# A change to a kernel

A Trainium2 kernel in raw Bass. Each change is traced through the code before it is run; then its result is given, and at the end why.

## The inputs

The reference program's inputs, by name, type and shape:

~~~text
x: float32 [2, 1024, 256]
ctx_1024: float32 [2, 64, 256]
mask_BxSxS2_ik1: int32 [2, 1024, 64]
L0_xattn_Wq: float32 [256, 256]
L0_xattn_bq: float32 [256]
L0_xattn_Wk: float32 [256, 256]
L0_xattn_bk: float32 [256]
L0_xattn_Wv: float32 [256, 256]
L0_xattn_bv: float32 [256]
L0_xattn_Wo: float32 [256, 256]
L0_xattn_bo: float32 [256]
L0_ffn_P_w: float32 [64, 256]
L0_ffn_U1: float32 [12, 64]
L0_ffn_U2: float32 [12, 64]
L0_ffn_U3: float32 [12, 64]
L0_ffn_W1: float32 [12, 256, 256]
L0_ffn_W2: float32 [12, 256, 256]
L0_ffn_b2: float32 [12, 256]
~~~

## The kernel

This version passes the check below. Parts that the changes do not touch are left out, as marked.

~~~python
from contextlib import ExitStack
import concourse.bass as bass
from concourse import mybir
ALU = mybir.AluOpType
ACT = mybir.ActivationFunctionType
AX_X = mybir.AxisListType.X
F32 = mybir.dt.float32
F32R = mybir.dt.float32r
BF16 = mybir.dt.bfloat16
I32 = mybir.dt.int32
U32 = mybir.dt.uint32
P = 128
# ... lines 13 to 15 left out
TOP_K = 3
def xattn_ffn_kernel(nc: bass.Bass, x, mask, ctx_t, wq_t, bq, wk_t, bk, wv_t, bv, wo_t, bo,
                     p_w, u_t, w1_t, w2_t, b2, out):
    BATCH, SEQ, D = x.shape
# ... lines 20 to 22 left out
    C = D // P
    TPB = SEQ // P
    T = BATCH * TPB
    EXPERTS = w1_t.shape[1]
    PAIRS = EXPERTS // 2
    ROUTES = 3 * EXPERTS
# ... lines 29 to 31 left out
    CHUNKS = 2 * PAIRS
    RING = 3
    SCALE = float(DK) ** -0.5
    assert 2 * KEYS == P and C == 2 and EXPERTS % 2 == 0 and CHUNKS == T - 4
# ... lines 36 to 41 stand in the diff
    assert REGION % P == 0 and (REGION // P) * EXPERTS <= 256
    def slot1(t):
        return t if t <= S else 2 * t - S - 1
# ... lines 45 to 47 left out
    HALF = P // 2
    KBD = 7
    V_SET = KBD + 2 * BATCH
    SETUP = V_SET + 2
    ROW = 32
    SUMS = EXPERTS + 1
# ... lines 54 to 61 stand in the diff
        def sem(name):
            return ctx.enter_context(nc.semaphore(name))
        x_all = sb("x_all", [P, T, D])
# ... lines 65 to 75 left out
        u_sb = sb("u_sb", [p_w.shape[0], ROUTES])
        b2_sb = sb("b2_sb", [3 * ROW, D])
        stage = sb("stage", [P, RING, C, 2 * D])
        ident = sb("ident", [P, P])
# ... lines 80 to 144 left out
        before = sb("before", [P, P], BF16)
        ones_b = sb("ones_b", [P, P], BF16)
        picked = sb("picked", [P, EXPERTS], BF16)
        taken = sb("taken", [P, EXPERTS], BF16)
        at_rank = sb("at_rank", [P, EXPERTS, TOP_K])
        h_rows = nc.dram_tensor("h_rows", (ZERO_ROW + P, D), F32)
        y_rows = nc.dram_tensor("y_rows", (BLOCKS * P, D), F32)
# ... lines 152 to 154 left out
        w_all = per_tile[:, base:base + T * 3 * TOP_K].bitcast(F32).rearrange("p (t r k) -> p t r k", t=T, r=3)
        base += T * 3 * TOP_K
        h_row = per_tile[:, base:base + S * TOP_K].rearrange("p (t k) -> p t k", t=S)
        base += S * TOP_K
        y_row = per_tile[:, base:base + S * TOP_K].rearrange("p (t k) -> p t k", t=S)
        flat = lambda w: w[:, :, :].rearrange("p c n -> p (c n)")
        prob_f, prob_tf, s_df, stage_f = flat(prob), flat(prob_t), flat(s_d), stage[:, :, :, :].rearrange("p r c n -> p (r c n)")
        quarter = lambda w, i: w[:, i * D:(i + 1) * D]
# ... lines 163 to 169 stand in the diff
        bt_l = [quarter(kbd_lf, i).rearrange("p (c t) -> p c t", c=C) for i in range(HT)]
        w2_h, w2_l = (w[:, PAIRS:CHUNKS, :, :].rearrange("p n c o -> p (n c o)") for w in (w_h, w_l))
        zero_rows = wo_sb[:, 0, :]
        consts = flat(wv_sb)
        region_of, marks, w_step = (consts[:, i * 16:i * 16 + EXPERTS] for i in range(3))
        lane, lane_row = consts[:, 48:49], consts[:, 49:50]
        row_end, row_count, blocks_of, block_end, region_left, ended = (
# ... lines 177 to 189 stand in the diff
        banks = ctx.enter_context(nc.psum_tensor("banks", [P, 8, 512], F32))
        ps_s = banks[:, 0:2, :].rearrange("p b (h k) -> p (b h) k", k=KEYS)
        ps_pt = banks[:, 2:4, :].rearrange("p b n -> p (b n)").rearrange("p (j t) -> p j t", t=P)
        ps_v = banks[:, 4, 0:HP * 2 * VW]
        ps_x = banks[:, 5, 0:D].rearrange("p (c t) -> p c t", c=C)
        ps_a = banks[:, 6, 0:D].rearrange("p (c t) -> p c t", c=C)
        ps_o = banks[:, 6, 0:D]
        ps_q = banks[:, 7, 0:D].rearrange("p (c t) -> p c t", c=C)
        ps_o_last = banks[:, 7, P:P + D]
        ps_g = banks[:, 6, 0:C * ROUTES].rearrange("p (c r) -> p c r", c=C)
        ps_t = banks[:, 5, 0:D].rearrange("p (c t) -> p c t", c=C)
        ps_c3 = banks[0:3 * ROW, 7, 0:P]
# ... lines 202 to 208 stand in the diff
                                 .to_broadcast([P, 2 * C, HPG, KEYS]),
                                 head_in[:, :].unsqueeze(1).unsqueeze(3).to_broadcast([P, 2 * C, HPG, KEYS]),
                                 ALU.mult).then_inc(signal, 1)
        def place_low_keys(engine, b, signal):
            engine.tensor_tensor(kbd_l[:, b, :, :, :],
# ... lines 214 to 216 left out
        def mask_keys(engine, b, signal):
            engine.wait_ge(mask_in[b], 16)
            engine.tensor_scalar(mask_bias[:, b * TPB:(b + 1) * TPB, :], mask_all[:, b * TPB:(b + 1) * TPB, :],
# ... lines 220 to 260 left out
        xf_copied, xf_hi, xf_lo = sem("xf_copied"), sem("xf_hi"), sem("xf_lo")
# ... lines 262 to 264 left out
        z_copied = sem("z_copied")
        shift2_ready = sem("shift2_ready")
        rank_consts = sem("rank_consts")
        sel_set, rank_done, rank_used, row_set, taken_set = (
# ... lines 269 to 282 stand in the diff
        pair_done = sem("pair_done")
        acc = sem("acc")
# ... lines 285 to 294 left out
        def _(sp):
            sp.dma_start(wk_sb[:, :, :], rows(wk_t)).then_inc(k_in, 16)
            sp.dma_start(x_all[:, 0:1, :], x_dram[0][:, 0:1, :]).then_inc(x_in[0], 16)
            sp.dma_start(wq_sb[:, :, :], rows(wq_t)).then_inc(q_in, 16)
            sp.dma_start(x_all[:, 1:2, :], x_dram[0][:, 1:2, :]).then_inc(x_in[1], 16)
            sp.dma_start(mask_all[:, 0:TPB, :], mask_dram[0]).then_inc(mask_in[0], 16)
            sp.dma_start(wv_sb[:, :, :], rows(wv_t)).then_inc(v_in, 16)
            sp.dma_start(bv_sb[:, :], bv.partition_broadcast(P)).then_inc(bv_in, 16)
            sp.dma_start(bo_sb[:, :], bo.partition_broadcast(P)).then_inc(bo_in, 16)
            sp.dma_start(x_all[:, 2:TPB, :], x_dram[0][:, 2:TPB, :]).then_inc(x_in[2], 16)
            sp.dma_start(wo_sb[:, :, :], rows(wo_t)).then_inc(o_in, 16)
            sp.dma_start(pw_sb[:, :], p_w).then_inc(ffn_in, 16)
            sp.dma_start(u_sb[:, :], u_t).then_inc(ffn_in, 16)
            for i in range(3):
                sp.dma_start(b2_sb[i * ROW:i * ROW + EXPERTS, :], b2).then_inc(ffn_in, 16)
            sp.dma_start(mask_all[:, TPB:T, :], mask_dram[1]).then_inc(mask_in[1], 16)
            sp.dma_start(x_all[:, TPB:T, :], x_dram[1]).then_inc(x_in[3], 16)
            for n in range(CHUNKS):
                layer, pair = n // PAIRS, n % PAIRS
                if n >= RING:
# ... lines 315 to 331 stand in the diff
            for i in range(ZEROS):
                sp.wait_ge(tails_set[i], 16 * EXPERTS // ZEROS + (16 if i == 0 else 0))
# ... lines 334 to 347 stand in the diff
                store(t)
            sp.wait_ge(stored, 16 * T)
        @block.gpsimd
        def _(pool):
            pool.memset(ident[:, :], 0.0).then_inc(consts_set, 1)
# ... lines 353 to 360 left out
            pool.affine_select(out=ident[:, :], in_=ident[:, :], compare_op=ALU.not_equal, fill=1.0, base=0,
# ... lines 362 to 368 left out
            pool.tensor_tensor(head_in[:, :], head_of[:, 0:HPG], head_of[:, HPG:HPC], ALU.add).then_inc(consts_set, 1)
# ... lines 370 to 376 left out
            def inverse_deviation(t):
                pool.wait_ge(stats_ready, t + 1)
                pool.tensor_tensor(var_eps[:, :], mean_var[:, 1:2], eps[:, :], ALU.add).then_inc(var_ready, 1)
                pool.wait_ge(var_ready, t + 1)
                pool.tensor_tensor(rstd[:, :], var_eps[:, :], minus_half[:, :], ALU.pow).then_inc(rstd_ready, 1)
            def inverse_deviation2(t):
                pool.wait_ge(stats2_ready, t + 1)
                pool.tensor_tensor(var_eps2[:, :], mean_var2[:, 1:2], eps[:, :], ALU.add).then_inc(var2_ready, 1)
                pool.wait_ge(var2_ready, t + 1)
                if t >= 2:
                    pool.wait_ge(xf_ready, t)
                pool.tensor_tensor(rstd2[:, :], var_eps2[:, :], minus_half[:, :], ALU.pow).then_inc(rstd2_ready, 1)
                if t >= 2:
                    pool.wait_ge(rstd2_ready, t + 1)
                    pool.tensor_scalar(shift2[:, :], mean_var2[:, 0:1], rstd2[:, 0:1], -1.0,
                                       ALU.mult, ALU.mult).then_inc(shift2_ready, 1)
            def add_output_bias(t):
                pool.wait_ge(xn_ready, t + 1)
                pool.tensor_tensor(x_all[:, t, :], x_all[:, t, :], bo_sb[:, :], ALU.add).then_inc(xb_ready, 1)
# ... lines 396 to 399 left out
            def rank_constants():
                pool.memset(ones_b[:, :], 1.0).then_inc(rank_consts, 1)
                pool.wait_ge(rank_consts, 1)
                pool.affine_select(out=before[:, :], in_=ones_b[:, :], compare_op=ALU.is_gt, fill=0.0, base=0,
                                   pattern=[[1, P]], channel_multiplier=-1).then_inc(rank_consts, 1)
                pool.iota(taken[:, :], pattern=[[REGION // P, EXPERTS]], base=0, channel_multiplier=0,
                          allow_small_or_imprecise_dtypes=True).then_inc(rank_consts, 1)
                pool.wait_ge(setup_dve, SETUP)
                pool.iota(region_of, pattern=[[REGION, EXPERTS]], base=0, channel_multiplier=0,
# ... lines 409 to 412 left out
                          allow_small_or_imprecise_dtypes=True).then_inc(rank_consts, 1)
                pool.iota(lane_row, pattern=[[1, 1]], base=0, channel_multiplier=P,
# ... lines 415 to 420 stand in the diff
            def attention(t):
                inverse_deviation(t)
# ... lines 423 to 469 left out
            def send_h(t):
                pool.wait_ge(row_set, t + 1)
                pool.wait_ge(h_weighed, TOP_K * (t + 1))
# ... lines 473 to 514 stand in the diff
            act.dma_start(ctx_sb[:, :, :], rows(ctx_t)).then_inc(ctx_in, 16)
            act.dma_start(bk_sb[:, :], bk).then_inc(ctx_in, 16)
            act.dma_start(bq_sb[:, :], bq).then_inc(bq_in, 16)
            def copy_xt(t):
# ... lines 519 to 521 left out
                nc.scalar.activation(xn_t[:, :, :], ps_x, ACT.Copy).then_inc(xt_copied, 1)
            def q_high(t):
# ... lines 524 to 533 left out
                for group in range(2):
                    r = slice(group * HALF, (group + 1) * HALF)
                    nc.scalar.activation(q_hl[r, :, group, :], q[r, :, :], ACT.Copy).then_inc(q_hi, 1)
                nc.scalar.activation(q_h[:, :, :], q[:, :, :], ACT.Copy).then_inc(q_full, 1)
# ... lines 538 to 542 left out
            def copy_pt(t):
                if later(t, 1):
                    act.wait_ge(pv_done, t)
                for half in range(2):
                    act.wait_ge(pt_done, 2 * t + half + 1)
                    j = half * HP // 2
                    nc.scalar.activation(prob_t[:, j:j + HP // 2, :], ps_pt[:, j:j + HP // 2, :],
                                         ACT.Copy).then_inc(pt_copied, 1)
            def a_high(t):
# ... lines 552 to 554 left out
                nc.scalar.activation(a_h[:, :, :], ps_a, ACT.Copy).then_inc(a_hi, 1)
            def copy_xf(t):
# ... lines 557 to 559 left out
                nc.scalar.activation(xf_t[:, :, :], ps_t, ACT.Copy).then_inc(xf_copied, 1)
                nc.scalar.activation(xf_buffers(t)[0][:, :, :], ps_t, ACT.Copy).then_inc(xf_hi, 1)
            def copy_z(t):
# ... lines 563 to 565 left out
                nc.scalar.activation(z_sb[:, :, :].rearrange("p r e -> p (r e)"), ps_z, ACT.Copy).then_inc(z_copied, 1)
            act.wait_ge(consts_set, 8)
            nc.scalar.activation(ident_b[:, :], ident[:, :], ACT.Copy).then_inc(ident_b_set, 1)
            copy_xt(0)
            act.wait_ge(setup_dve, 3)
            for half in range(2):
                nc.scalar.activation(kt_hh[half * HALF:(half + 1) * HALF, :, 0, :].bitcast(F32R),
                                     kt[0:HALF, :, :], ACT.Copy).then_inc(kt_hh_set, 1)
# ... lines 574 to 580 left out
            nc.scalar.activation(wo_h[:, :, :], wo_sb[:, :, :], ACT.Copy).then_inc(wo_hi, 1)
            act.wait_ge(ffn_in, 80)
            act.wait_ge(consts_set, 12)
            for i in range(3):
                r = slice(i * ROW, i * ROW + EXPERTS)
                nc.scalar.activation(b2_hhl[r, :], b2_sb[r, :], ACT.Copy).then_inc(b2_hi, 1)
# ... lines 587 to 595 left out
            def split_weights(g, r):
                act.wait_ge(w_in[r], g * 16 + 16)
                nc.scalar.activation(w_h[:, g * RING + r, :, :], stage[:, r, :, :], ACT.Copy).then_inc(w_hi, 1)
# ... lines 599 to 620 left out
            def h_high(t):
                act.wait_ge(ht_done, t - S + 1)
                nc.scalar.activation(h_buffers(t)[0][:, :, :], ps_t, ACT.Copy).then_inc(h_hi, 1)
            def copy_c3t(t):
                act.wait_ge(c3t_done, t + 1)
                nc.scalar.activation(c3_t[:, :], ps_c3, ACT.Copy).then_inc(c3t_copied, 1)
            def gelu(t):
# ... lines 628 to 630 left out
                elif t > 0:
                    act.wait_ge(h_weighed, TOP_K * t)
                nc.scalar.activation(h[:, :], h_in[:, :], ACT.Gelu).then_inc(h_ready, 1)
            def weigh_h(t):
                act.wait_ge(h_ready, t + 1)
                if t >= 2:
                    act.wait_ge(h_sent[t % 2], 16 * TOP_K * (t // 2))
# ... lines 638 to 640 left out
            def first_pair(t):
                act.wait_ge(route, ROUTE_STEPS * (t + 1))
                act.wait_ge(acc, SUMS * slot1(t))
                act.wait_ge(pair_done, PAIRS * slot1(t) + 1)
# ... lines 645 to 647 left out
            def normalise2(t):
                act.wait_ge(xft_done, t)
                act.wait_ge(shift2_ready, t - 1)
                nc.scalar.activation(xf[:, :], x_all[:, t, :], ACT.Identity, bias=shift2[:, 0:1],
# ... lines 652 to 661 left out
            def block_high(j):
                act.wait_ge(block_t, j + 1)
                if j >= HT:
                    act.wait_ge(block_done, j - HT + 1)
                nc.scalar.activation(bt_h[j % HT], banks[:, j % HT, 0:D].rearrange("p (c t) -> p c t", c=C),
# ... lines 667 to 675 stand in the diff
            for j in range(BLOCKS):
                if j + 2 < BLOCKS:
# ... lines 678 to 681 left out
            def experts(t, ahead=True):
                first_pair(t + 1)
                if ahead:
                    normalise2(t + 2)
                h_high(t)
                copy_c3t(t)
                gelu(t + 1)
                if ahead:
                    copy_xf(t + 2)
                    copy_z(t + 2)
            experts(S)
# ... lines 693 to 697 left out
        def _(dve):
            def statistics(t, parts, dst, done, ready, waited):
                dve.bn_stats(parts[:, :], x_all[:, t, :]).then_inc(done, 1)
# ... lines 701 to 705 left out
            def stats2(t):
                if t >= 3:
                    dve.wait_ge(shift2_ready, t - 2)
                statistics(t, bn2, mean_var2, bn2_done, stats2_ready, waited2)
# ... lines 710 to 721 left out
            def q_low(t):
# ... lines 723 to 725 left out
                for group in range(2):
                    r = slice(group * HALF, (group + 1) * HALF)
                    other = slice((1 - group) * HALF, (2 - group) * HALF)
# ... lines 729 to 731 left out
            def max_scores(t):
                dve.wait_ge(s_done, t + 1)
                dve.tensor_reduce(s_max[:, :], ps_s, AX_X, ALU.max).then_inc(s_maxed, 1)
# ... lines 735 to 755 left out
            def add_attention(t):
# ... lines 757 to 759 left out
                dve.tensor_tensor(x_all[:, t, :], o, x_all[:, t, :], ALU.add).then_inc(x2_ready, 1)
# ... lines 761 to 770 left out
            for c in range(C):
                dve.tensor_scalar(kt[:, c, :], banks[:, 0, c * P:(c + 1) * P], bk_sb[:, c:c + 1], SCALE,
                                  ALU.add, ALU.mult).then_inc(setup_dve, 1)
# ... lines 774 to 788 left out
            def add_value_bias(b):
                dve.wait_ge(v_done, b + 1)
                for side in range(2):
# ... lines 792 to 794 left out
                    dve.tensor_tensor(v_ext[r, b, :, side * VW:side * VW + DK], v, bias,
                                      ALU.add).then_inc(setup_dve, 1)
# ... lines 797 to 834 left out
            def xf_low(t):
# ... lines 836 to 838 left out
                dve.tensor_tensor(low[:, :, :], ps_t, high[:, :, :].bitcast(F32), ALU.subtract).then_inc(xf_lo, 1)
# ... lines 840 to 843 left out
            def find_top(t):
                n = ROUTE_STEPS * t
                dve.wait_ge(z_copied, t + 1)
# ... lines 847 to 852 left out
                dve.tensor_tensor(top_d[:, :, :], top[:, :, 0:TOP_K],
                                  top[:, :, 0:1].to_broadcast([P, 3, TOP_K]), ALU.subtract).then_inc(route, 1)
                for r in range(3):
                    dve.max_index(top_i[:, r, :], top[:, r, :], z_sb[:, r, :]).then_inc(route, 1)
            def combine_weights(t):
# ... lines 858 to 865 left out
                dve.tensor_reduce(e_sum[:, :], e, AX_X, ALU.add).then_inc(route, 1)
# ... lines 867 to 872 left out
                if t < S:
                    if t > 0:
                        dve.wait_ge(rank_done, t)
                    with nc.allow_low_precision(reason="zeros and ones"):
                        dve.tensor_reduce(picked[:, :], at_e[:, 1, :, :], AX_X, ALU.add).then_inc(sel_set, 1)
# ... lines 878 to 882 left out
                dve.tensor_reduce(c_all[:, t, :, :], w_at_e[:, :, :, :], AX_X, ALU.add).then_inc(route, 1)
            def rows_of(t):
                dve.wait_ge(rank_done, t + 1)
                dve.tensor_tensor(at_rank[:, :, :], at_e[:, 1, :, :],
                                  ps_rank.unsqueeze(2).to_broadcast([P, EXPERTS, TOP_K]), ALU.mult).then_inc(rank_used, 1)
                if t < S - 1:
                    with nc.allow_low_precision(reason="whole numbers up to 256"):
                        dve.tensor_tensor(taken[:, :], taken[:, :], picked[:, :], ALU.add).then_inc(taken_set, 1)
                dve.wait_ge(rank_used, t + 1)
                with nc.allow_low_precision(reason="whole numbers, as integers"):
                    dve.tensor_reduce(h_row[:, t, :], at_rank[:, :, :].rearrange("p e k -> p k e"), AX_X,
                                      ALU.add).then_inc(row_set, 1)
            def sum_pair(slot, pair, weights, sums, added):
                dve.wait_ge(pair_done, PAIRS * slot + pair + 1)
                for e in (2 * pair, 2 * pair + 1):
# ... lines 898 to 904 left out
                    dve.scalar_tensor_tensor(out=sums[e % 2][:, :], in0=product, scalar=weights[:, e:e + 1],
                                             in1=sums[e % 2][:, :], op0=ALU.mult, op1=ALU.add).then_inc(acc, 1)
            def last_sum(slot, sums, dst):
                dve.wait_ge(acc, SUMS * slot + EXPERTS)
                dve.tensor_tensor(dst, sums[0][:, :], sums[1][:, :], ALU.add).then_inc(acc, 1)
            def layer1_pairs(t, pairs, last=True):
                for pair in pairs:
                    if pair == 0:
                        dve.wait_ge(route, ROUTE_STEPS * (t + 1))
                    if pair == 0 and later(t, 1):
                        dve.wait_ge(h_ready, t)
                    sum_pair(slot1(t), pair, c_all[:, t, 0, :], sum1, 0)
                    if pair == PAIRS - 1 and last:
                        last_sum(slot1(t), sum1, h_in[:, :])
            def start_layer2(t):
# ... lines 920 to 922 left out
                dve.tensor_tensor(sum2[0][:, :], ps_y, x_all[:, t, :], ALU.add).then_inc(y_added, 1)
                dve.wait_ge(y_added, t + 1)
            def layer2_pairs(t, pairs):
                for pair in pairs:
                    sum_pair(slot2(t), pair, c_all[:, t, 1, :], sum2, 1)
                    if pair == PAIRS - 1:
                        last_sum(slot2(t), sum2, x_all[:, t, :])
# ... lines 930 to 945 left out
            layer1_pairs(0, range(0, 2))
# ... lines 947 to 949 left out
            layer1_pairs(0, range(2, 3))
            a_low(T - 1)
            layer1_pairs(0, range(3, PAIRS - 1))
            xf_low(1)
            add_attention(T - 1)
            layer1_pairs(0, range(PAIRS - 1, PAIRS))
            stats2(2)
# ... lines 957 to 970 stand in the diff
                dve.tensor_tensor(square, row_count.unsqueeze(2).to_broadcast([P, EXPERTS, EXPERTS]),
                                  marks.unsqueeze(1).to_broadcast([P, EXPERTS, EXPERTS]), ALU.is_gt).then_inc(table, 1)
                dve.wait_ge(table, 4)
                dve.tensor_reduce(blocks_of, square, AX_X, ALU.add).then_inc(table, 1)
                dve.wait_ge(table, 5)
                dve.tensor_tensor(square, up_to, blocks_of.unsqueeze(1).to_broadcast([P, EXPERTS, EXPERTS]),
                                  ALU.mult).then_inc(table, 1)
                dve.tensor_scalar(region_left, blocks_of, float(-P), float(REGION), ALU.mult, ALU.add).then_inc(table, 1)
                dve.wait_ge(table, 6)
                dve.tensor_reduce(block_end, square, AX_X, ALU.add).then_inc(table, 1)
                dve.wait_ge(table, 8)
                dve.tensor_scalar(ended, block_end, lane, None, ALU.is_le).then_inc(table, 1)
                dve.wait_ge(table, 9)
                dve.tensor_tensor(ended_left, ended, region_left, ALU.mult).then_inc(table, 1)
                dve.tensor_tensor(ended_w, ended, w_step, ALU.mult).then_inc(table, 1)
# ... lines 986 to 995 stand in the diff
                    dve.tensor_tensor(past, h_row.rearrange("p t k -> p (t k)").unsqueeze(2)
                                      .to_broadcast([P, n_row, EXPERTS - 1]),
                                      region_of[:, 1:EXPERTS].unsqueeze(1).to_broadcast([P, n_row, EXPERTS - 1]),
                                      ALU.is_ge).then_inc(y_step, 1)
                if step == 1:
                    dve.wait_ge(y_step, 1)
                    dve.wait_ge(table, 7)
                    dve.tensor_tensor(past, past, region_left[:, 0:EXPERTS - 1].unsqueeze(1)
                                      .to_broadcast([P, n_row, EXPERTS - 1]), ALU.mult).then_inc(y_step, 1)
                if step == 2:
                    dve.wait_ge(y_step, 2)
                    dve.tensor_reduce(y_shift, past, AX_X, ALU.add).then_inc(y_step, 1)
                if step == 3:
                    dve.wait_ge(y_step, 3)
# ... lines 1010 to 1031 stand in the diff
                                  bt_h[j % HT].bitcast(F32), ALU.subtract).then_inc(block_lo, 1)
            def add_bias(t):
                dve.wait_ge(y_done, t + 1)
                dve.tensor_tensor(x_all[:, t, :], ps_y, x_all[:, t, :], ALU.add).then_inc(y_added, 1)
            for j in range(BLOCKS):
# ... lines 1037 to 1039 left out
                if j == 5:
                    combine_weights(S + 1)
                if 6 <= j < 10:
# ... lines 1043 to 1054 stand in the diff
                    xf_low(t + 2)
                layer2_pairs(t, range(1, 4))
                if ahead:
# ... lines 1058 to 1071 stand in the diff
                (lh, ll), (rh, rl) = left, right
                terms = [(c, a, b) for c in range(C) for a, b in ((lh, rh), (ll, rh), (lh, rl))]
                for i, (c, a, b) in enumerate(terms):
                    ins = pe.matmul(dst, a(c), b(c), start=(i == 0), stop=(i == len(terms) - 1))
                return ins
            def whole(w):
                return lambda c: w[:, c, :]
            def keys_project(m):
                for c in range(C):
                    ins = pe.matmul(banks[:, 0, m * P:(m + 1) * P], wk_sb[:, c, m * P:(m + 1) * P],
                                    ctx_sb[:, c, :], start=(c == 0), stop=(c == C - 1))
                ins.then_inc(kt_done, 1)
            def values_project(b):
                pe.wait_ge(v_in, 16)
                pe.wait_ge(setup_dve, 1)
                for c in range(C):
                    ins = pe.matmul(banks[:, 2 + b, 0:D], ctx_dup[:, c, b, :, :].rearrange("p s k -> p (s k)"),
# ... lines 1089 to 1144 left out
            def transpose_a(t):
# ... lines 1146 to 1150 left out
                for c in range(C):
                    ins = pe.transpose(ps_a[:, c, :], a_n[:, c * P:(c + 1) * P], ident[:, :])
                ins.then_inc(at_done, 1)
            def output_project(t):
# ... lines 1155 to 1158 left out
                split_product(o, (whole(a_h), whole(a_l)), (whole(wo_h), whole(wo_l))).then_inc(o_done, 1)
            def transpose_xf(t):
                pe.wait_ge(xf_ready, t + 1)
                if t == 0:
# ... lines 1163 to 1170 stand in the diff
                    ins = pe.transpose(ps_t[:, c, :], xf[:, c * P:(c + 1) * P], ident[:, :])
                ins.then_inc(xft_done, 1)
            def logits(t):
                pe.wait_ge(xf_copied, t + 1)
                if t == 1:
# ... lines 1176 to 1183 stand in the diff
                    ins = pe.matmul(ps_z, xf_t[:, c, :], router_w[:, c, :], start=(c == 0), stop=(c == C - 1))
                ins.then_inc(z_done, 1)
            def transpose_h(t):
                pe.wait_ge(h_ready, t + 1)
                pe.wait_ge(xf_lo, min(t + 2, T))
                for c in range(C):
                    ins = pe.transpose(ps_t[:, c, :], h[:, c * P:(c + 1) * P], ident[:, :])
                ins.then_inc(ht_done, 1)
            def transpose_c3(t):
                pe.wait_ge(c3_lo, t + 1)
                if t > 0:
                    pe.wait_ge(y_added, t)
                pe.wait_ge(z_copied, min(max(t, S) + 2, T))
                pe.transpose(ps_c3, c3_hlh[:, :, :].rearrange("p k r -> p (k r)"), ident[:, :]).then_inc(c3t_done, 1)
# ... lines 1198 to 1200 left out
            def expert_pairs(slot, pairs, left, layer):
                for pair in pairs:
                    if slot > 0:
                        pe.wait_ge(acc, SUMS * slot - SUMS + 2 * pair + 2)
                    n = layer * PAIRS + pair
                    split_product(banks[:, BANK[pair], :], left,
                                  (lambda c: w_h[:, n, c, :], lambda c: w_l[:, n, c, :])).then_inc(pair_done, 1)
            def xf_parts(t):
                return [whole(part) for part in xf_buffers(t)]
# ... lines 1210 to 1216 stand in the diff
                else:
                    pe.wait_ge(rank_consts, 10)
                pe.matmul(ps_rank, before[:, :], picked[:, :], start=True, stop=False)
# ... lines 1220 to 1227 stand in the diff
            keys_project(1)
            pe.wait_ge(consts_set, 8)
            transpose_x(0)
# ... lines 1231 to 1276 left out
            pe.wait_ge(w_split, PAIRS)
            pe.wait_ge(s_ready, T)
            pe.wait_ge(xf_lo, 1)
# ... lines 1280 to 1289 left out
            expert_pairs(0, range(5, PAIRS), xf_parts(0), 0)
            output_project(T - 1)
            logits(1)
            rank(0)
            pe.wait_ge(w_split, CHUNKS)
            for t in range(1, S + 1):
                pe.wait_ge(xf_lo, t + 1)
# ... lines 1297 to 1308 stand in the diff
                    pe.wait_ge(acc, SUMS * S + 2 * j + 2)
                else:
                    pe.wait_ge(block_lo, j - HT + 1)
                for c in range(C):
                    ins = pe.transpose(banks[:, j % HT, c * P:(c + 1) * P], h_in_block[j % LOADS][:, c * P:(c + 1) * P],
# ... lines 1314 to 1320 stand in the diff
                else:
                    pe.wait_ge(block_out, j - HT + 1)
# ... lines 1323 to 1332 stand in the diff
                if j % 3 == 2 and 1 <= j // 3 <= S:
                    expert_bias(j // 3 - 1)
                if j % 3 == 1 and 1 <= j // 3 <= S:
                    transpose_c3(j // 3 - 1)
            pe.wait_ge(block_lo, BLOCKS)
            def experts(t, ahead=True):
                pe.wait_ge(xf_lo, t + 2)
                expert_pairs(slot1(t + 1), range(0, 3), xf_parts(t + 1), 0)
                transpose_h(t)
                transpose_c3(t)
                if t == S:
                    pe.wait_ge(block_out, BLOCKS)
                expert_pairs(slot1(t + 1), range(3, PAIRS), xf_parts(t + 1), 0)
                expert_bias(t)
                pe.wait_ge(h_lo, t - S + 1)
                if ahead:
                    transpose_xf(t + 2)
                expert_pairs(slot2(t), range(0, 3), h_parts(t), 1)
                if ahead:
                    logits(t + 2)
                else:
                    transpose_h(t + 1)
                    transpose_c3(t + 1)
                expert_pairs(slot2(t), range(3, PAIRS), h_parts(t), 1)
# ... lines 1357 to 1397 left out
~~~

## The check

Each version is built for the chip and then run in the instruction-level simulator with its race detector on. The run must end, and the outputs must be finite and agree with the reference within bounds. A version can fail by a data race, a semaphore race, a deadlock, NaN or inf, wrong values, a read of memory that it has not written, or a refusal by the build. The simulator fills memory that was never written with NaN and refuses most reads of bytes that still belong to an earlier tile.

## Change 1, to the kernel above

~~~diff
--- before.py
+++ after.py
@@ -36,6 +36,7 @@
     def later(t, n):
         return not isinstance(t, int) or t >= n
     S = 12
+    FETCH_ORDER = [(g + i, k) for g in range(0, S, 2) for k in range(TOP_K) for i in range(2)]
     REGION = (S + 1) * P
     ZERO_ROW = EXPERTS * REGION
     BLOCKS = (S * P * TOP_K + EXPERTS * (P - 1) + EXPERTS - TOP_K) // P
@@ -54,8 +55,9 @@
     BANK = (0, 1, 2, 3, 4, 6)
     ROUTE_TOP, ROUTE_EXP, ROUTE_INDEX, ROUTE_STEPS = 3, 4, 7, 13
     LOADS, STORES, HT, Y_BANK = 8, 4, 3, (3, 4, 6)
+    FETCHES, BATCH_REGS = 12, 24
     ZEROS = 4
-    TABLE = 14
+    TABLE = 15
     with ExitStack() as ctx:
         def sb(name, shape, dt=F32):
             return ctx.enter_context(nc.sbuf_tensor(name, shape, dt))
@@ -163,7 +165,8 @@
         h_w = [[quarter(prob_tf, 0), quarter(prob_tf, 1), quarter(prob_tf, 2)],
                [quarter(prob_tf, 3), quarter(s_df, 2), quarter(s_df, 3)]]
         h_in_block = [quarter(stage_f, i) for i in range(LOADS)]
-        y_block = [quarter(prob_f, i) for i in range(STORES)]
+        y_pair = [w[:, i * 2 * D:(i + 1) * 2 * D] for w, i in ((prob_f, 0), (prob_f, 1), (stage_f, 4), (stage_f, 5))]
+        y_fetched = [quarter(stage_f, i) for i in range(FETCHES)]
         kbd_hf = kbd_hh[:, :, :, :, :, :].rearrange("p b c g h k -> p (b c g h k)")
         kbd_lf = kbd_l[:, :, :, :, :].rearrange("p b c h k -> p (b c h k)")
         bt_h = [quarter(kbd_hf, i).rearrange("p (c t) -> p c t", c=C) for i in range(HT)]
@@ -177,13 +180,15 @@
             consts[:, 64 + i * 16:64 + i * 16 + EXPERTS] for i in range(6))
         ended_left, ended_w = (consts[:, 160 + i * 16:160 + i * 16 + EXPERTS] for i in range(2))
         left = consts[:, 192:193]
+        table_cols = consts[:, 256:256 + 3 * ROW]
         square = flat(wk_sb)[:, 0:EXPERTS * EXPERTS].rearrange("p (a b) -> p a b", a=EXPERTS)
         up_to = flat(wk_sb)[:, 160:160 + EXPERTS * EXPERTS].rearrange("p (a b) -> p a b", a=EXPERTS)
         n_row = S * TOP_K
         past = flat(wq_sb)[:, 0:n_row * (EXPERTS - 1)].rearrange("p (r e) -> p r e", r=n_row)
         y_shift = flat(wq_sb)[:, 448:448 + n_row]
         int_row = bo_sb[:, :].bitcast(I32)
-        end_row, block_row, block_w = int_row[:, 0:EXPERTS], int_row[:, 16:17], int_row[:, 17:18]
+        end_row = int_row[0:1, 0:EXPERTS]
+        table_rows = int_row[0:2, 32:32 + BLOCKS]
         sum2 = [s_d[:, :, :].rearrange("p h k -> p (h k)")[:, i * D:(i + 1) * D] for i in range(2)]
         h_in = xn
         h = xn_t[:, :, :].rearrange("p c t -> p (c t)")
@@ -202,7 +207,7 @@
         ps_y = banks[:, 7, P:P + D]
         ps_z = banks[:, 7, P + D:P + D + ROUTES]
         ps_end = banks[:, 7, P + D + ROUTES:P + D + ROUTES + EXPERTS]
-        ps_rank = banks[:, 5, D:D + EXPERTS]
+        ps_rank = banks[:, 7, P + D + ROUTES + EXPERTS:P + D + ROUTES + 2 * EXPERTS]
         def place_high_keys(engine, b, signal):
             engine.tensor_tensor(kbd_hh[:, b, :, :, :, :].rearrange("p c g h k -> p (c g) h k"),
                                  kt_hh[:, :, :, b * KEYS:(b + 1) * KEYS].rearrange("p c g k -> p (c g) k").unsqueeze(2)
@@ -269,14 +274,15 @@
             sem(n) for n in ("sel_set", "rank_done", "rank_used", "row_set", "taken_set"))
         h_weighed = sem("h_weighed")
         h_sent = [sem(f"h_sent{i}") for i in range(2)]
-        end_done, table = sem("end_done"), sem("table")
+        table, table_t = sem("table"), sem("table_t")
         zeros_set, tails_set = sem("zeros_set"), [sem(f"tails_set{i}") for i in range(ZEROS)]
         block_in = [sem(f"block_in{i}") for i in range(LOADS)]
         block_t, block_hi, block_lo = sem("block_t"), sem("block_hi"), sem("block_lo")
         block_done, block_out = sem("block_done"), sem("block_out")
         y_sent = [sem(f"y_sent{i}") for i in range(STORES)]
         y_step = sem("y_step")
-        y_back = [sem(f"y_back{t}") for t in range(S)]
+        y_back = [sem(f"y_back{i}") for i in range(FETCHES)]
+        y_summed = sem("y_summed")
         c3_hi, c3_lo = sem("c3_hi"), sem("c3_lo")
         c3t_done, c3t_copied = sem("c3t_done"), sem("c3t_copied")
         y_done, y_added = sem("y_done"), sem("y_added")
@@ -315,17 +321,24 @@
                     sp.wait_ge(w_split, n - RING + 1)
                 sp.dma_start(stage[:, n % RING, :, :],
                              w_dram[layer][:, :, pair * 2 * D:(pair + 1) * 2 * D]).then_inc(w_in[n % RING], 16)
+            def values(engine, row, most):
+                return nc.values_load_multi_w_load_instructions(
+                    row, engines=[engine], min_val=0, max_val=most,
+                    skip_runtime_bounds_check_because="the table holds no other values")[1]
             sp.wait_ge(zeros_set, 1)
             sp.dma_start(h_rows[ZERO_ROW:ZERO_ROW + P, :], zero_rows).then_inc(tails_set[0], 16)
             sp.wait_ge(table, 2)
+            ends = values(mybir.EngineType.SP, end_row, ZERO_ROW)
             for e in range(EXPERTS):
-                row = sp.value_load(end_row[0:1, e:e + 1], min_val=e * REGION, max_val=e * REGION + S * P)
-                sp.dma_start(h_rows[bass.ds(row, P), :], zero_rows).then_inc(tails_set[e * ZEROS // EXPERTS], 16)
+                sp.dma_start(h_rows[bass.ds(ends[e], P), :], zero_rows).then_inc(tails_set[e * ZEROS // EXPERTS], 16)
+            first_rows = []
             def load_block(j):
-                row = sp.value_load(block_row[j:j + 1, 0:1], min_val=0, max_val=ZERO_ROW)
+                if j % BATCH_REGS == 0:
+                    last = min(j + BATCH_REGS, BLOCKS)
+                    first_rows.extend(values(mybir.EngineType.SP, table_rows[0:1, j:last], ZERO_ROW))
                 if j >= LOADS:
                     sp.wait_ge(block_t, j - LOADS + 1)
-                sp.dma_start(h_in_block[j % LOADS], h_rows[bass.ds(row, P), :]).then_inc(block_in[j % LOADS], 16)
+                sp.dma_start(h_in_block[j % LOADS], h_rows[bass.ds(first_rows[j], P), :]).then_inc(block_in[j % LOADS], 16)
             sp.wait_ge(table, TABLE)
             for i in range(2):
                 sp.wait_ge(h_sent[i], 16 * TOP_K * S // 2)
@@ -334,14 +347,18 @@
             for j in range(LOADS):
                 load_block(j)
             for j in range(BLOCKS):
-                sp.wait_ge(block_out, j + 1)
-                sp.dma_start(y_rows[j * P:(j + 1) * P, :], y_block[j % STORES]).then_inc(y_sent[j % STORES], 16)
+                if j % 2 or j == BLOCKS - 1:
+                    i, n = j // 2, j % 2 + 1
+                    sp.wait_ge(block_out, j + 1)
+                    sp.dma_start(y_rows[2 * i * P:(2 * i + n) * P, :].rearrange("(b p) d -> p b d", b=n),
+                                 y_pair[i % STORES][:, 0:n * D].rearrange("p (b d) -> p b d", b=n)
+                                 ).then_inc(y_sent[i % STORES], 16)
                 if j + LOADS < BLOCKS:
                     load_block(j + LOADS)
             def store(t):
                 sp.dma_start(out_dram[:, t // TPB, t % TPB, :], x_all[:, t, :]).then_inc(stored, 16)
             for t in range(S):
-                sp.wait_ge(y_back[t], 16 * TOP_K)
+                sp.wait_ge(y_summed, FETCH_ORDER.index((t, TOP_K - 1)) + 1)
                 store(t)
             for t in range(S, T):
                 sp.wait_ge(acc, SUMS * slot2(t) + SUMS)
@@ -415,6 +432,7 @@
                           allow_small_or_imprecise_dtypes=True).then_inc(rank_consts, 1)
                 pool.memset(w_step, float(2 * C * D - D)).then_inc(rank_consts, 1)
                 pool.memset(zero_rows, 0.0).then_inc(zeros_set, 1)
+                pool.memset(table_cols, 0.0).then_inc(zeros_set, 1)
                 pool.wait_ge(rank_consts, 8)
                 pool.memset(marks[:, 0:1], -1.0).then_inc(rank_consts, 1)
                 pool.memset(w_step[:, 0:EXPERTS:2], float(D)).then_inc(rank_consts, 1)
@@ -473,42 +491,43 @@
                 for k in range(TOP_K):
                     pool.indirect_dma_start(out=h_rows[:, :], out_offset=bass.IndirectOffsetOnAxis(h_row[:, t, k:k + 1], 0),
                                             in_=h_w[t % 2][k], in_offset=None).then_inc(h_sent[t % 2], 16)
-            def fetch_y(t, k):
-                if k > 0:
-                    pool.wait_ge(y_back[t], 16 * k)
-                else:
-                    pool.wait_ge(y_added, t + 1)
-                pool.indirect_dma_start(out=x_all[:, t, :], out_offset=None, in_=y_rows[:, :],
-                                        in_offset=bass.IndirectOffsetOnAxis(y_row[:, t, k:k + 1], 0),
-                                        compute_op=ALU.add).then_inc(y_back[t], 16)
+            def fetch_y(i):
+                t, k = FETCH_ORDER[i]
+                if i >= FETCHES:
+                    pool.wait_ge(y_summed, i - FETCHES + 1)
+                pool.indirect_dma_start(out=y_fetched[i % FETCHES], out_offset=None, in_=y_rows[:, :],
+                                        in_offset=bass.IndirectOffsetOnAxis(y_row[:, t, k:k + 1], 0)
+                                        ).then_inc(y_back[i % FETCHES], 16)
             exponentials(0)
             inverse_deviation2(1)
+            inverse_deviation2(2)
             exponentials(1)
-            inverse_deviation2(2)
             for t in range(1, S + 1):
-                send_h(t - 1)
                 if t < S:
                     inverse_deviation2(t + 2)
                     exponentials(t + 1)
+                send_h(t - 1)
             exponentials(S + 1)
             for t in range(S + 1):
                 split_c3(t)
             inverse_deviation2(S + 2)
-            fetches = [(g + i, k) for g in range(0, S, 4) for k in range(TOP_K) for i in range(4)]
             pool.wait_ge(y_step, 4)
+            pool.wait_ge(block_t, BLOCKS)
             for i in range(STORES):
-                pool.wait_ge(y_sent[i], 16 * len(range(i, BLOCKS, STORES)))
-            for t, k in fetches[0:8]:
-                fetch_y(t, k)
+                pool.wait_ge(y_sent[i], 16 * len(range(i, (BLOCKS + 1) // 2, STORES)))
+            for i in range(8):
+                fetch_y(i)
             split_c3(S + 1)
             exponentials(S + 2)
+            for i in range(8, 10):
+                fetch_y(i)
             inverse_deviation2(S + 3)
-            for t, k in fetches[8:20]:
-                fetch_y(t, k)
+            for i in range(10, 20):
+                fetch_y(i)
             exponentials(S + 3)
             split_c3(S + 2)
-            for t, k in fetches[20:]:
-                fetch_y(t, k)
+            for i in range(20, len(FETCH_ORDER)):
+                fetch_y(i)
             split_c3(S + 3)
         @block.scalar
         def _(act):
@@ -667,9 +686,10 @@
                                      ACT.Copy).then_inc(block_hi, 1)
             def block_copy(j):
                 act.wait_ge(block_done, j + 1)
-                if j >= STORES:
-                    act.wait_ge(y_sent[j % STORES], 16 * (j // STORES))
-                nc.scalar.activation(y_block[j % STORES], banks[:, Y_BANK[j % HT], 0:D], ACT.Copy).then_inc(block_out, 1)
+                i = j // 2
+                if i >= STORES:
+                    act.wait_ge(y_sent[i % STORES], 16 * (i // STORES))
+                nc.scalar.activation(quarter(y_pair[i % STORES], j % 2), banks[:, Y_BANK[j % HT], 0:D], ACT.Copy).then_inc(block_out, 1)
             gelu(S)
             block_high(0)
             block_high(1)
@@ -957,14 +977,15 @@
             find_top(1)
             rows_of(0)
             combine_weights(1)
+            stats2(3)
             def table_ends():
                 dve.wait_ge(rank_consts, 10)
                 dve.tensor_tensor(up_to, iota_e[:, :].unsqueeze(2).to_broadcast([P, EXPERTS, EXPERTS]),
                                   iota_e[:, :].unsqueeze(1).to_broadcast([P, EXPERTS, EXPERTS]), ALU.is_ge)
-                dve.wait_ge(end_done, 1)
+                dve.wait_ge(rank_done, S)
                 dve.tensor_copy(row_end, ps_end).then_inc(table, 1)
                 dve.wait_ge(table, 1)
-                dve.tensor_copy(end_row, row_end).then_inc(table, 1)
+                dve.tensor_copy(end_row, row_end[0:1, :]).then_inc(table, 1)
                 dve.tensor_tensor(row_count, row_end, region_of, ALU.subtract).then_inc(table, 1)
             def table_blocks():
                 dve.wait_ge(table, 3)
@@ -986,10 +1007,13 @@
                 dve.wait_ge(table, 10)
                 dve.tensor_reduce(left, ended_left, AX_X, ALU.add).then_inc(table, 1)
                 dve.wait_ge(table, 11)
-                with nc.allow_low_precision(reason="whole numbers, as integers"):
-                    dve.tensor_reduce(block_w, ended_w[:, 0:EXPERTS - 1], AX_X, ALU.add).then_inc(table, 1)
+                dve.wait_ge(zeros_set, 2)
+                dve.tensor_reduce(table_cols[:, 1:2], ended_w[:, 0:EXPERTS - 1], AX_X, ALU.add).then_inc(table, 1)
                 dve.wait_ge(table, 12)
-                dve.tensor_scalar(block_row, left, lane_row, float(ZERO_ROW), ALU.add, ALU.min).then_inc(table, 1)
+                dve.tensor_scalar(table_cols[:, 0:1], left, lane_row, float(ZERO_ROW), ALU.add, ALU.min).then_inc(table, 1)
+            def table_as_rows():
+                dve.wait_ge(table_t, 1)
+                dve.tensor_copy(table_rows, banks[0:2, 7, 0:BLOCKS]).then_inc(table, 1)
             def rows_of_y(step):
                 if step == 0:
                     dve.wait_ge(row_set, S)
@@ -1010,22 +1034,23 @@
                     dve.tensor_tensor(y_row.rearrange("p t k -> p (t k)"), h_row.rearrange("p t k -> p (t k)"), y_shift,
                                       ALU.subtract).then_inc(y_step, 1)
             for t in range(1, S + 1):
+                if t == S:
+                    table_blocks()
                 layer1_pairs(t, range(1, 2))
                 xf_low(t + 1)
-                layer1_pairs(t, range(2, 3))
-                if t < S:
-                    stats2(t + 2)
-                else:
-                    table_blocks()
-                layer1_pairs(t, range(3, 4))
+                layer1_pairs(t, range(2, 4))
                 if t < S:
                     find_top(t + 1)
+                else:
+                    table_as_rows()
                 layer1_pairs(t, range(4, PAIRS))
                 if t < S:
                     rows_of(t)
                     if t == S - 1:
                         table_ends()
                     combine_weights(t + 1)
+                    if t < S - 1:
+                        stats2(t + 3)
             def block_low(j):
                 dve.wait_ge(block_hi, j + 1)
                 dve.tensor_tensor(bt_l[j % HT], banks[:, j % HT, 0:D].rearrange("p (c t) -> p c t", c=C),
@@ -1043,12 +1068,21 @@
                     rows_of_y(j - 6)
                 if j % 3 == 1 and 2 <= j // 3 <= S + 1:
                     add_bias(j // 3 - 2)
-            def experts(t, ahead=True):
+            def add_y(first, last):
+                for i in range(first, last):
+                    t, k = FETCH_ORDER[i]
+                    if k > 0:
+                        dve.wait_ge(y_summed, FETCH_ORDER.index((t, k - 1)) + 1)
+                    dve.wait_ge(y_back[i % FETCHES], 16 * (i // FETCHES) + 16)
+                    dve.tensor_tensor(x_all[:, t, :], x_all[:, t, :], y_fetched[i % FETCHES], ALU.add).then_inc(y_summed, 1)
+            def experts(t, y, ahead=True):
                 if ahead:
                     stats2(t + 2)
                 layer1_pairs(t + 1, range(1, 3))
                 h_low(t)
-                layer1_pairs(t + 1, range(3, PAIRS))
+                layer1_pairs(t + 1, range(3, 5))
+                add_y(y[0], y[1])
+                layer1_pairs(t + 1, range(5, PAIRS))
                 start_layer2(t)
                 layer2_pairs(t, range(0, 1))
                 if ahead:
@@ -1058,14 +1092,17 @@
                     find_top(t + 2)
                 else:
                     h_low(t + 1)
+                add_y(y[1], y[2])
                 layer2_pairs(t, range(4, PAIRS))
                 if ahead:
                     combine_weights(t + 2)
-            experts(S)
-            experts(S + 1)
-            experts(S + 2, ahead=False)
+            experts(S, (0, 0, 2))
+            experts(S + 1, (2, 9, 12))
+            experts(S + 2, (12, 20, 27), ahead=False)
             start_layer2(T - 1)
-            layer2_pairs(T - 1, range(PAIRS))
+            layer2_pairs(T - 1, range(4))
+            add_y(27, S * TOP_K)
+            layer2_pairs(T - 1, range(4, PAIRS))
         @block.tensor
         def _(pe):
             def split_product(dst, left, right):
@@ -1163,8 +1200,6 @@
                     pe.wait_ge(xt_copied, T)
                 else:
                     pe.wait_ge(xf_lo, t)
-                if 2 <= t <= S + 1:
-                    pe.wait_ge(rank_used, t - 1)
                 if t > S + 1:
                     pe.wait_ge(h_lo, t - S - 1)
                 for c in range(C):
@@ -1176,8 +1211,10 @@
                     pe.wait_ge(x2_ready, T)
                 if t > 0:
                     pe.wait_ge(z_copied, t)
+                if 2 <= t <= S:
+                    pe.wait_ge(rank_used, t - 1)
                 if t == S + 1:
-                    pe.wait_ge(table, 1)
+                    pe.wait_ge(table, TABLE)
                 if t > S + 1:
                     pe.wait_ge(y_added, t - 1)
                 for c in range(C):
@@ -1210,7 +1247,7 @@
             def h_parts(t):
                 return [whole(part) for part in h_buffers(t)]
             def rank(t):
-                pe.wait_ge(xf_lo, t + 2)
+                pe.wait_ge(z_copied, t + 2)
                 pe.wait_ge(sel_set, t + 1)
                 if t > 0:
                     pe.wait_ge(taken_set, t)
@@ -1220,8 +1257,14 @@
                 pe.matmul(ps_rank, ones_b[:, :], taken[:, :], start=False, stop=True).then_inc(rank_done, 1)
             def row_ends():
                 pe.wait_ge(z_copied, S + 1)
+                pe.wait_ge(sel_set, S)
+                pe.wait_ge(taken_set, S - 1)
+                pe.wait_ge(rank_used, S - 1)
                 pe.matmul(ps_end, ones_b[:, :], picked[:, :], start=True, stop=False)
-                pe.matmul(ps_end, ones_b[:, :], taken[:, :], start=False, stop=True).then_inc(end_done, 1)
+                pe.matmul(ps_end, ones_b[:, :], taken[:, :], start=False, stop=True)
+            def transpose_table():
+                pe.wait_ge(table, TABLE - 1)
+                pe.transpose(ps_c3, table_cols, ident[:, :]).then_inc(table_t, 1)
             pe.wait_ge(k_in, 16)
             pe.wait_ge(ctx_in, 32)
             keys_project(0)
@@ -1297,12 +1340,17 @@
                 expert_pairs(slot1(t), range(0, 2), xf_parts(t), 0)
                 transpose_xf(t + 1)
                 expert_pairs(slot1(t), range(2, 4), xf_parts(t), 0)
-                logits(t + 1)
+                if t == S:
+                    transpose_table()
+                else:
+                    logits(t + 1)
                 expert_pairs(slot1(t), range(4, PAIRS), xf_parts(t), 0)
+                if t == S - 1:
+                    row_ends()
                 if t < S:
                     rank(t)
-                if t == S - 1:
-                    row_ends()
+                else:
+                    logits(S + 1)
             def transpose_block(j):
                 pe.wait_ge(block_in[j % LOADS], 16 * (j // LOADS) + 16)
                 if j < HT:
@@ -1314,7 +1362,7 @@
                                        ident[:, :])
                 ins.then_inc(block_t, 1)
             def multiply_block(j):
-                start = pe.value_load(block_w[j:j + 1, 0:1], min_val=0, max_val=(PAIRS - 1) * 2 * C * D + D)
+                start = first_weights[j]
                 pe.wait_ge(block_lo, j + 1)
                 if j < HT:
                     pe.wait_ge(acc, SUMS * S + 2 * (j + HT) + 2)
@@ -1323,10 +1371,20 @@
                 part = lambda w: lambda c: w[:, bass.ds(start + c * 2 * D, D)]
                 split_product(banks[:, Y_BANK[j % HT], 0:D], (lambda c: bt_h[j % HT][:, c, :], lambda c: bt_l[j % HT][:, c, :]),
                               (part(w2_h), part(w2_l))).then_inc(block_done, 1)
+            def load_weight_places(j):
+                last = min(j + BATCH_REGS, BLOCKS)
+                first_weights.extend(nc.values_load_multi_w_load_instructions(
+                    table_rows[1:2, j:last], engines=[mybir.EngineType.PE], min_val=0,
+                    max_val=(PAIRS - 1) * 2 * C * D + D,
+                    skip_runtime_bounds_check_because="the table holds no other values")[1])
+            first_weights = []
             pe.wait_ge(table, TABLE)
+            load_weight_places(0)
             transpose_block(0)
             transpose_block(1)
             for j in range(BLOCKS):
+                if j == BATCH_REGS - 4:
+                    load_weight_places(BATCH_REGS)
                 if j + 2 < BLOCKS:
                     transpose_block(j + 2)
                 multiply_block(j)
~~~

### Trace

1. Hunks in order.
- `FETCH_ORDER` lists 36 (tile, k) pairs. `FETCHES` is 12, `BATCH_REGS` is 24, `TABLE` goes 14 to 15.
- `y_block` becomes `y_pair`, and `y_fetched` is 12 quarters of `stage`. `table_cols`, `end_row` and `table_rows` are new or altered views.
- `ps_rank` moves from bank 5 to bank 7.
- Semaphores: `end_done` goes, `table_t` and `y_summed` come, `y_back` is one per fetch slot.
- SP loads registers in batches, stores y blocks in pairs, and stores tiles after `y_summed`.
- Pool: one more memset, fetches without accumulate, `inverse_deviation2` earlier, `send_h` later.
- ACT: `block_copy` writes `y_pair`.
- DVE: the table goes through a transpose, `stats2` moves, `add_y` is added.
- PE: waits of `transpose_xf`, `logits`, `rank` and `row_ends` change; `transpose_table` and `load_weight_places` are added.

2. Sizes. `BANK` has six entries, so PAIRS = 6, EXPERTS = 12, CHUNKS = 12, T = 16, D = 256, ROUTES = 36. BLOCKS = 6141 // 128 = 47. `stage` holds 3·2·512 = 3072 floats, exactly 12 quarters. The loads use quarters 0 to 7. `y_pair` 2 and 3 are floats 2048 to 3071, quarters 8 to 11, so they are disjoint from the loads.

3. Can a fetch overwrite `stage` while it is read? Pool waits `block_t` 47, after which PE has read every loaded block, and each `y_sent[i]` at 16·6, since 24 pair stores over four slots make six each. The store for j = 46 is i = 23 with n = 1. Both readers are covered by those waits.

4. Does `ps_rank` fit and stay ordered in bank 7? It takes columns 432 to 443 of 512. `rank(t)` waits `z_copied` t+2, so ACT has read `logits(t+1)`. `taken_set` t follows DVE's read of the previous rank. `logits(t)` for t from 2 to 12 waits `rank_used` t-1. `logits(13)` waits `table` 15, which DVE raises after its reads of `ps_rank`, `ps_end` and the transposed table. PE issues the accumulation groups here one after the other, so no start flag clears an open group.

5. Table counts: `table_ends` gives 3. `table_blocks` gives 4, 5, 6, 7 (`region_left`), 8 (`block_end`), 9, 10, 11, 12 (`left`), 13 and 14. `transpose_table` waits 14, and the copy makes 15. The zeros of `table_cols` are ordered by `dve.wait_ge(zeros_set, 2)`. `table_rows` is rows 0 and 1, 47 columns, matching `banks[0:2, 7, 0:BLOCKS]`.

6. Register batches: SP loads 0 to 23, then 24 to 46 at `load_block(24)`, when the first batch has been issued. PE loads its second batch at j = 20, with four earlier values still live. The Trainium skill does not say how many registers there are; the old code also loaded one value per block.

7. Does moving `stats2` create a cycle? `stats2(3)` waits `shift2_ready` 1, given by `inverse_deviation2(2)`, now placed before `exponentials(1)`. In loop trip t Pool runs `inverse_deviation2(t + 2)`, whose statistics come at the end of DVE trip t-1 (or before the loop for t = 1). The last is `stats2(13)` at t = 10. `stats2(14)` stays in `experts(S)`. No cycle shows in the printed lines.

8. The fetch ring, first trips. Fetches 0 to 11 need no `y_summed`. Pool issues 0 to 7, then `split_c3(13)`, `exponentials(14)`, 8 and 9, `inverse_deviation2(15)`, then 10 to 19. DVE's `experts(12)` adds 0 and 1. `experts(13)` adds 2 to 8, all issued, then 9 to 11. Fetch 19 needs `y_summed` 8, and `add_y(2, 9)` gives 9. So `exponentials(15)` is reached before `combine_weights(15)` needs it.

9. Last trips. After `split_c3(14)` Pool runs fetches 20 to 35 and only then `split_c3(15)`. Fetch i waits `y_summed` at i - 11: fetch 31 needs 20, fetch 32 needs 21, fetch 35 needs 24. DVE's `experts(S + 2, (12, 20, 27), ahead=False)` runs `add_y(12, 20)`, bringing `y_summed` to 20. Then come layer 1 pair 5, `start_layer2(14)`, layer 2 pair 0, `layer2_pairs(t, range(1, 4))`, `h_low(15)`, and only then `add_y(20, 27)`. Is any of that held by Pool's last split?

10. Layer 2 pair 3 of tile 14 waits `pair_done` at PAIRS·slot2(14) + 4. On PE, with `ahead` false, the order is `expert_pairs(slot2(t), range(0, 3), ...)`, `transpose_h(t + 1)`, `transpose_c3(t + 1)`, `expert_pairs(slot2(t), range(3, PAIRS), ...)`. So pair 3 comes behind `transpose_c3(15)`, whose first line is `pe.wait_ge(c3_lo, t + 1)`, a wait for 16.

11. Can `c3_lo` reach 16 sooner? Pool calls `split_c3` for 0 to 12, then 13, 14 and 15: sixteen calls for waits of t + 1. Its body is left out, but the waits fix one increment per tile, and tile 15's call follows fetch 35. The cycle is: DVE at pair 3 waits for PE; PE at `transpose_c3(15)` waits for Pool's `split_c3(15)`; Pool at fetch 32 waits for `y_summed` 21; that increment is DVE's `add_y` of i = 20, behind pair 3. No timing breaks it. The old fetches waited only on `y_added` and their own DMA semaphore, so they never waited on a DVE sum.

12. Remaining places. `add_y` of tiles 0 and 1 follows `start_layer2(12)` with `dve.wait_ge(y_added, t + 1)`, so the bias sums are finished. The second and third sums of a tile wait for its previous `y_summed`. Each `y_back` slot is reused only after its sum. SP's stores wait for the index of (t, 2) plus one, so no store runs ahead.

13. Weighing: data ordering, PSUM sharing and table values close. The cycle among DVE, PE and Pool holds on every schedule, in the last `experts` call. The left-out body of `split_c3` is the only reservation, and it is a small one. The forecast is a run that stops with these three engines waiting.

Verdict before the run: it deadlocks (chance of passing: 5 in 100).

### Result

The version deadlocked.

~~~text
DeadlockException: Deadlock detected!
simulate(): machine quiescent with 6 timeline(s) still parked — deadlock:
  Core 0: PL waits for DVE, DVE waits for PE, PE waits for PL.
  The program has branches, so an instruction said to be still to come may never run.
  Core 0: PL is stuck at I-1293 (RegisterMove, just before kernel.py:498): y_summed (Sem219) is 20 and must be >= 21. DVE I-3871 (TensorTensor, kernel.py:1077) would add 1, but comes 5 instructions after I-3863, where DVE is stuck; 15 more instructions would add to it.
  Core 0: DVE is stuck at I-3863 (EventSemaphore, just before kernel.py:925): pair_done (Sem226) is 111 and must be >= 112. PE I-7005 (Matmult, kernel.py:1112) would add 1, but comes 7 instructions after I-6997, where PE is stuck; 8 more instructions would add to it.
  Core 0: PE is stuck at I-6997 (EventSemaphore, just before kernel.py:1234): c3_lo (Sem221) is 15 and must be >= 16. PL I-1311 (TensorTensor, kernel.py:486) would add 1, but comes 10 instructions after I-1293, where PL is stuck.
  Core 0: SP is stuck at I-616 (DMACopy, kernel.py:359): y_summed (Sem219) is 20 and must be >= 23. DVE I-3871 (TensorTensor, kernel.py:1077) would add 1, but comes 5 instructions after I-3863, where DVE is stuck; 15 more instructions would add to it.
  Core 0: ACT is stuck at I-2290 (Activation, kernel.py:645): c3t_done (Sem222) is 15 and must be >= 16. PE I-6998 (Matmult, kernel.py:1234) would add 1, but comes 1 instruction after I-6997, where PE is stuck.
~~~

## Trying a fix

Steps 9 to 11 found it: PL lacks `y_summed` 21 (at 20), DVE `pair_done` 112 (111), PE `c3_lo` 16 (15). `split_c3(S + 3)` must precede fetch 32; after fetch 23, needing sum 12, `combine_weights(15)` already implies every sum awaited.

~~~diff
--- before.py
+++ after.py
@@ -527,7 +527,9 @@
             exponentials(S + 3)
             split_c3(S + 2)
-            for i in range(20, len(FETCH_ORDER)):
+            for i in range(20, 24):
                 fetch_y(i)
             split_c3(S + 3)
+            for i in range(24, len(FETCH_ORDER)):
+                fetch_y(i)
         @block.scalar
         def _(act):
~~~

The last split now waits for no sum beyond 12, so PE passes `transpose_c3(15)` and DVE reaches `add_y(20, 27)`. That sum needs fetches up to 26, which need `y_summed` 15, supplied by `add_y(12, 20)`. The last fetch needs 24, supplied before `add_y(27, 36)`. The left-out body of `split_c3` likely waits for the transpose of tile 14, which needs no later fetch. A race in the last sums or stores may still be hidden, a small risk. Chance of passing: 89 in 100.

The patched version passed the check.

The run confirms the order: the check passes with `split_c3(S + 3)` after fetch 23, though the patched version was not run on a chip. The patch cures the fault, since PE no longer depends on fetch 32. It gives up issuing fetches 24 to 31 ahead of that split; the fetch ring stays whole. The forecast's wait inside `split_c3` is a guess at left-out lines, marked likely. No other place to mend shows in the printed lines.

## Why change 1 failed

An engine program stuck at a wait cannot reach a later increment, so what the consumer needs from the fetching engine before it gives the awaited count, directly or through any other engine, must stand ahead of the fetch that waits for that count. The rule comes from the code and the message. Before the change, fetches waited on `y_added` and their own `y_back`, not on a DVE sum of fetched rows. The same waits stand in the chip's program, so a chip would hang too (not run).

The trace in hindsight. The forecast was right, and steps 9 to 11 decided it. One sentence of step 11 is too wide: the old fetches did wait on a DVE sum, since `add_bias` raises `y_added` with a `tensor_tensor` add; what they did not wait on is a DVE sum of fetched rows. The cycle does not rest on that sentence. Recounts agree: BLOCKS 47, table 15, fetch 19 needs 8, fetch 35 needs 24. The left-out body of `split_c3`, noted in step 11, was the reservation in step 13; the message settles it, with a Pool instruction that would raise `c3_lo` standing 10 after the stuck one. Step 6 left the register supply open; the failing version built, which settles that it was accepted. The ordering argued in steps 3, 4 and 12 is supported by the patched version, which keeps those lines and passes with the race detector on.

To carry over. When a fetch loop gains a ring wait on a consumer's count, compute the count each fetch needs and check that the consumer reaches it without anything the fetching engine issues after that fetch, following the chain through third engines up to the last tile.
